# A change to a kernel

A Trainium2 kernel in raw Bass. Each change is traced through the code before it is run; then its result is given, and at the end why.

## The inputs

From the reference program:

~~~python
kernel_name = 'mk_adj_resnorm_d4_adj_r2_17e9ee'
~~~

The reference program's inputs, by name, type and shape:

~~~text
x: float32 [16, 512, 256]
adj: float32 [16, 512, 512]
L0_gnn_W1: float32 [256, 256]
L0_gnn_b1: float32 [256]
L0_gnn_W2: float32 [256, 256]
L0_gnn_b2: float32 [256]
L0_gnn_W3: float32 [256, 256]
L0_gnn_b3: float32 [256]
L1_gnn_W: float32 [256, 256]
L1_gnn_a: float32 [512, 1]
L2_gnn_W: float32 [256, 512]
L3_gnn_Wp: float32 [8, 256, 32]
L3_gnn_bp: float32 [8, 32]
L3_gnn_C: float32 [8, 32, 32]
~~~

## The kernel

This version passes the check below. Parts that the changes do not touch are left out, as marked.

~~~python
from contextlib import ExitStack
import concourse.bass as bass
from concourse import mybir
fp32 = mybir.dt.float32
f32r = mybir.dt.float32r
ALU = mybir.AluOpType
ACT = mybir.ActivationFunctionType
P = 128
NEG_INF = -9.0e15
ALPHA = 0.2
# ... lines 11 to 21 stand in the diff
        self.sem, self.names = sem, names
        self.place = {n: i + 1 for i, n in enumerate(names)}
        self.given = 0
    def at(self, name, graph):
        return graph * len(self.names) + self.place[name]
    def one(self, name):
        assert self.names[self.given % len(self.names)] == name, (name, self.names[self.given % len(self.names)])
        self.given += 1
        return 1
def build(nc, x, adj, W1, b1, W2, b2, W3, b3, gatW, gata, sageW, Wp, bp, C, out):
    B, N, F = x.shape
    T = N // P
    K = F // P
    H, _, DH = Wp.shape
    HT = P // DH
    with ExitStack() as ctx:
        def sb(name, shape, dt=fp32):
            return ctx.enter_context(nc.sbuf_tensor(name, shape, dt))
        def sem(name):
            return ctx.enter_context(nc.semaphore(name))
        adjN = sb("adjN", [P, T, N])
        adjF = [sb(f"adjF{i}", [P, T, N]) for i in range(2)]
        adjH = [sb(f"adjH{i}", [P, T, N], f32r) for i in range(2)]
        adjL = sb("adjL", [P, T, N], f32r)
        x0, x1, x2, x3 = (sb(f"x{i}", [P, T, F]) for i in range(4))
        xTH, xTL = sb("xTH", [P, K, N], f32r), sb("xTL", [P, K, N], f32r)
        sH, sL = sb("sH", [P, T, F], f32r), sb("sL", [P, T, F], f32r)
        E = sb("E", [P, T, N])
        pH, pL = sb("pH", [P, T, N], f32r), sb("pL", [P, T, N], f32r)
        zt_at = nc.sbuf_base
        zTH, zTL = sb("zTH", [P, K, N], f32r), sb("zTL", [P, K, N], f32r)
        A = sb("A", [P, T, F])
# ... lines 54 to 72 left out
        bias1, bias2, biasp = sb("bias1", [P, K]), sb("bias2", [P, K]), sb("biasp", [P, K])
        bias3 = sb("bias3", [P, 1, F])
        rawW = adjF[0][:].rearrange("p t n -> p (t n)").rearrange("p (w k f) -> p w k f", w=4, k=K)
        stage1 = adjF[1][:].rearrange("p t n -> p (t n)")
# ... lines 77 to 82 left out
        deg = [sb(f"deg{i}", [P, T]) for i in range(2)]
        rdeg = sb("rdeg", [P, T])
        wcol = sb("wcol", [P, T, 2])
        smax, nmax, ssum, rsum = (sb(n, [P, T]) for n in ("smax", "nmax", "ssum", "rsum"))
        stats = {s: sb(f"stats{s}", [P, T, 6]) for s in "FB"}
        mv = {s: sb(f"mv{s}", [P, T, 2]) for s in "FB"}
# ... lines 89 to 119 stand in the diff
        pool_turn, dve_turn = sem("pool_turn"), sem("dve_turn")
        raw_loaded, zeroed, w_split, w_moved, w_copied = (
            sem(n) for n in ("raw_loaded", "zeroed", "w_split", "w_moved", "w_copied"))
        RAW_LOADS = 4 + 1 + 1 + K + 3 + 1 + H
        SPREADS = 6 * 2
        SETUP_SPLITS = 15
        f_units = F_pe.names
        f_bank = {u: i % 3 for i, u in enumerate(f_units)}
        f_reader = {}
# ... lines 129 to 141 stand in the diff
            b_reader[u] = (B_act, u)
        b_reader["ag0"], b_reader["ag1"] = (B_dve, "u0"), (B_dve, "u1")
        def hold(eng, turn, events, name, graph):
            eng.wait_ge(events.sem, events.at(name, graph))
            eng.sem_inc(turn, 1)
        def f32(ap):
            return ap.bitcast(fp32)
        def walk(front, back, graph_f, graph_b):
            for step in ORDER:
                half, name = step.split(".", 1)
                if half == "F" and graph_f is not None:
                    front(name, graph_f[0], graph_f[1])
                if half == "B" and graph_b is not None:
                    back(name, graph_b[0], graph_b[1])
        def graphs(eng, front, back):
            walk(front, back, (0, 0), None)
# ... lines 158 to 164 left out
        def _(sp):
            def load_adj(b):
                sp.dma_start(adjN[:], adj[b].rearrange("(t p) m -> p t m", p=P)).then_inc(adj_loaded, 16)
            def load_x(b):
                sp.dma_start(x0[:], x[b].rearrange("(t p) f -> p t f", p=P)).then_inc(x_loaded, 16)
            for i, w in enumerate((W1, W2, W3, gatW)):
                sp.dma_start(rawW[:, i], w.rearrange("(k p) f -> p k f", p=P)).then_inc(raw_loaded, 16)
            sp.dma_start(rawSage, sageW.rearrange("(o p) f -> p o f", p=P)).then_inc(raw_loaded, 16)
            with nc.allow_non_contiguous_dma(reason="512 numbers, once"):
                sp.dma_start(rawaSK, gata.rearrange("(s p) o -> p (s o)", p=P)).then_inc(raw_loaded, 16)
            load_adj(0)
            load_x(0)
            for k in range(K):
                sp.dma_start(rawWp[:, k, :].rearrange("p (h j) -> p h j", j=DH),
                             Wp[:, k * P:(k + 1) * P, :].rearrange("h p j -> p h j")).then_inc(raw_loaded, 16)
            with nc.allow_non_contiguous_dma(reason="256 numbers each, once"):
                sp.dma_start(bias1[:], b1.rearrange("(k p) -> p k", p=P)).then_inc(raw_loaded, 16)
                sp.dma_start(bias2[:], b2.rearrange("(k p) -> p k", p=P)).then_inc(raw_loaded, 16)
                sp.dma_start(biasp[:], bp.rearrange("(k h) j -> (h j) k", k=K)).then_inc(raw_loaded, 16)
            sp.dma_start(bias3[:, 0, :], b3.rearrange("(o f) -> o f", o=1).broadcast_to([P, F])).then_inc(raw_loaded, 16)
            sp.wait_ge(zeroed, 1)
            for h in range(H):
                r = h % HT * DH
                sp.dma_start(rawC[r:r + DH, h // HT, r:r + DH], C[h]).then_inc(raw_loaded, 16)
            def front(name, b, p):
                if name == "s0.1":
# ... lines 191 to 198 stand in the diff
                    dst = rep[:].rearrange("p (k h) n -> p k h n", k=K)[s * DH:(s + 1) * DH, :, h, :]
                    sp.dma_start(f32(dst), f32(part[h * DH:(h + 1) * DH])).then_inc(heads_spread[h // 2], 16)
            def back(name, b, p):
                if name == "Xp1":
                    sp.wait_ge(B_dve.sem, B_dve.at("Xp1", b))
                    for h in (0, 1):
                        spread(repP, (XpH, XpL, XpH), h)
                if name == "Xc1":
                    sp.wait_ge(B_dve.sem, B_dve.at("Xc1", b))
                    for h in (0, 1):
                        spread(repC, (XcH, XcH, XcL), h)
# ... lines 210 to 217 stand in the diff
            with sp.Fori(1, B - 3, 2) as g:
                walk(front, back, (g + 1, 0), (g, 1))
                walk(front, back, (g + 2, 1), (g + 1, 0))
            last = B - 1
            def front_last(name, b, p):
                if b < last:
                    front(name, b, p)
            walk(front_last, back, (B - 2, 0), (B - 3, 1))
            walk(front_last, back, (B - 1, 1), (B - 2, 0))
            walk(front, back, None, (B - 1, 1))
            sp.wait_ge(out_stored, 16 * B)
            sp.sem_inc(pool_turn, 1)
        @block.gpsimd
        def _(pool):
            pool.memset(rawC, 0.0).then_inc(zeroed, 1)
            pool.memset(ident[:], 0.0).then_inc(zeroed, 1)
            pool.memset(mhalf[:], -0.5).then_inc(zeroed, 1)
            pool.wait_ge(zeroed, 3)
# ... lines 236 to 251 stand in the diff
                if name == "xT1":
                    pool.wait_ge(F_pe.sem, F_pe.at("xT1", b))
                    pool.tensor_tensor(x0[:], x0[:], bias3[:].broadcast_to([P, T, F]), ALU.add).then_inc(ev.sem, ev.one("xb"))
                if name == "aL":
# ... lines 256 to 282 stand in the diff
            def front(name, b, p):
                ev = F_act
                def psum(unit):
                    act.wait_ge(F_pe.sem, F_pe.at(unit, b))
# ... lines 287 to 293 stand in the diff
                        last.then_inc(ev.sem, ev.one("deg"))
                elif name[:2] in ("xT", "yT"):
                    k = int(name[2])
                    act.activation(xTH[:, k, :], psum(name)[:], ACT.Copy).then_inc(ev.sem, ev.one(name))
                elif name[0] == "s":
                    q = int(name[3])
                    act.activation(sH[:, 2 * q:2 * q + 2, :], psum(name)[:].rearrange("p (t f) -> p t f", t=2),
                                   ACT.Copy).then_inc(ev.sem, ev.one(name))
                elif name[:2] in ("a0", "a1"):
                    h = int(name[3])
                    if name == "a0.0":
                        act.wait_ge(ev.sem, ev.at("deg", b))
                    bank = psum(name)
                    if name[:2] == "a1":
# ... lines 308 to 313 stand in the diff
                elif name[0] == "z":
                    t = int(name[1])
                    bank = psum("bc")
                    if t == 0:
                        act.wait_ge(ev.sem, ev.at("wc", b))
                    act.activation(E[:, t, :], bank[:], ACT.Identity, bias=wcol[:, t, 1:2]).then_inc(ev.sem, ev.one(name))
                elif name[0] == "e":
                    t = int(name[1])
# ... lines 322 to 330 stand in the diff
                        last = act.activation(sH[:, t, :], bank[:, j * F:(j + 1) * F], ACT.Copy, scale=rsum[:, t:t + 1])
                    last.then_inc(ev.sem, ev.one(name))
                elif name[:2] == "at":
                    q = int(name[2])
                    act.activation(E[:, q, :], psum(name)[:], ACT.Relu, scale=-1.0).then_inc(ev.sem, ev.one(f"r{q}"))
                    act.wait_ge(ev.sem, ev.at(f"r{q}", b))
                    act.activation(E[:, q, :], E[:, q, :], ACT.Exp, scale=-1.0).then_inc(ev.sem, ev.one(name))
            def back(name, b, p):
                ev = B_act
                def psum(unit):
                    act.wait_ge(B_pe.sem, B_pe.at(unit, b))
                    return BB[:, b_bank[unit], :]
                if name[:2] in ("zT", "vT"):
                    k = int(name[2])
                    act.activation(zTH[:, k, :], psum(name), ACT.Copy).then_inc(ev.sem, ev.one(name))
                elif name[0] in "GA" or name[:2] == "Xn":
                    q = int(name[-1])
                    dst = {"G": gH, "A": A, "X": XpN}[name[0]]
                    act.activation(dst[:, 2 * q:2 * q + 2, :], psum(name).rearrange("p (t f) -> p t f", t=2),
                                   ACT.Copy).then_inc(ev.sem, ev.one(name))
                elif name[:2] == "Xp":
                    g = int(name[2])
                    act.activation(XpH[:, g, :], psum(name), ACT.Identity, bias=biasp[:, g:g + 1]).then_inc(ev.sem, ev.one(name))
                elif name[:2] == "Xc":
                    g = int(name[2])
                    act.activation(XcH[:, g, :], psum(name), ACT.Copy).then_inc(ev.sem, ev.one(name))
                elif name[0] == "S":
                    i = int(name[1])
                    for j in range(2):
# ... lines 360 to 369 stand in the diff
            act.wait_ge(w_split, SETUP_SPLITS)
            graphs(act, front, back)
        @block.vector
        def _(dve):
            done = [0]
            def split(hi, lo, whole):
                dve.tensor_copy(hi, whole).then_inc(w_split, 1)
                done[0] += 1
                dve.wait_ge(w_split, done[0])
                dve.tensor_tensor(lo, whole, f32(hi), ALU.subtract).then_inc(w_split, 1)
                done[0] += 1
# ... lines 381 to 384 left out
            split(wH[:], wL[:], rawW)
            split(wpH[:], wpL[:], rawWp)
            for part in range(2):
                for k in range(K):
                    if k == 0:
                        dve.wait_ge(w_moved, part + 1)
                    bank = FB[part][:, k * F:(k + 1) * F]
                    dve.tensor_copy(sgH[:, k, part * F:(part + 1) * F], bank).then_inc(w_copied, 1)
                dve.wait_ge(w_copied, 2 * part + 2)
                for k in range(K):
                    last = dve.tensor_tensor(sgL[:, k, part * F:(part + 1) * F], FB[part][:, k * F:(k + 1) * F],
# ... lines 396 to 399 left out
            split(cH[:], cL[:], FB[2][:, 0:K * P].rearrange("p (k f) -> p k f", k=K))
# ... lines 401 to 404 left out
            dve.tensor_copy(wa[:], BB[:, 1, 0:2 * K].rearrange("p (k s) -> p k s", k=K)).then_inc(w_split, 1)
            done[0] += 1
            dve.wait_ge(w_split, done[0])
# ... lines 408 to 427 stand in the diff
                    dve.wait_ge(F_act.sem, F_act.at(unit, b))
# ... lines 429 to 439 stand in the diff
                    q = int(name[3])
# ... lines 441 to 449 stand in the diff
                    rows = x0[:, 2 * q:2 * q + 2, :]
                    dve.wait_ge(F_pe.sem, F_pe.at(name, b))
                    if q == 0:
# ... lines 453 to 462 stand in the diff
                    dve.wait_ge(F_act.sem, F_act.at(name, b))
                    if t == 0:
                        dve.wait_ge(F_pool.sem, F_pool.at("mask", b))
                    dve.scalar_tensor_tensor(out=e, in0=e, scalar=ALPHA, in1=e, op0=ALU.mult, op1=ALU.max)\
                        .then_inc(ev.sem, ev.one(f"l{t}"))
                    hold(dve, dve_turn, ev, f"l{t}", b)
                    dve.tensor_tensor_reduce(out=e, in0=e, in1=f32(pH[:, t, :]), scale=1.0, scalar=-3.0e38, op0=ALU.add,
                                             op1=ALU.max, accum_out=smax[:, t:t + 1]).then_inc(ev.sem, ev.one(f"m{t}"))
                    dve.wait_ge(ev.sem, ev.at(f"m{t}", b))
# ... lines 472 to 490 stand in the diff
                elif name[:2] == "at":
                    q = int(name[2])
                    rows = x1[:, 2 * q:2 * q + 2, :]
                    dve.wait_ge(F_act.sem, F_act.at(name, b))
                    dve.scalar_tensor_tensor(out=E[:, q, :], in0=FB[f_bank[name]][:], scalar=0.0, in1=E[:, q, :],
                                             op0=ALU.max, op1=ALU.add).then_inc(ev.sem, ev.one(f"r{q}"))
# ... lines 497 to 512 stand in the diff
                ev = B_dve
                def low(dst, unit, hi):
                    dve.wait_ge(B_act.sem, B_act.at(unit, b))
                    bank = BB[:, b_bank[unit], :]
                    if len(dst.shape) == 3:
                        bank = bank.rearrange("p (t f) -> p t f", t=dst.shape[1])
                    dve.tensor_tensor(dst, bank, f32(hi), ALU.subtract).then_inc(ev.sem, ev.one(unit))
                if name == "zT0":
                    dve.wait_ge(F_act.sem, F_act.at("deg", b))
                    dve.tensor_scalar(rdeg[:], deg[p][:], DEG_EPS, None, ALU.max).then_inc(ev.sem, ev.one("rd0"))
                    dve.wait_ge(ev.sem, ev.at("rd0", b))
                    dve.reciprocal(rdeg[:], rdeg[:]).then_inc(ev.sem, ev.one("rdeg"))
                if name[:2] in ("zT", "vT"):
                    k = int(name[2])
                    low(zTL[:, k, :], name, zTH[:, k, :])
# ... lines 528 to 535 stand in the diff
                    for j in range(2):
                        t = 2 * q + j
                        last = dve.scalar_tensor_tensor(out=A[:, t, :], in0=bank[:, j * F:(j + 1) * F],
                                                        scalar=rdeg[:, t:t + 1], in1=A[:, t, :], op0=ALU.mult, op1=ALU.add)
                    last.then_inc(ev.sem, ev.one(f"u{q}"))
                    rows = x2[:, 2 * q:2 * q + 2, :]
# ... lines 542 to 551 stand in the diff
                    dve.scalar_tensor_tensor(out=XpL[:, g, :], in0=BB[:, b_bank[name], :], scalar=biasp[:, g:g + 1],
                                             in1=f32(XpH[:, g, :]), op0=ALU.add, op1=ALU.subtract)\
                        .then_inc(ev.sem, ev.one(name))
# ... lines 555 to 557 left out
                elif name[0] == "S":
                    i = int(name[1])
                    m = i % T
                    for j in range(2):
                        dve.wait_ge(B_pe.sem, B_pe.at(f"S{i}.{j}", b))
                        if i >= 2:
                            dve.wait_ge(B_pe.sem, B_pe.at(f"PV{i - 2}", b))
                        dve.tensor_tensor(attn[(2 * i + j) % 4][:], BB[:, 2 * j:2 * j + 2, :],
                                          adjF[p][:, m:m + 1, :].broadcast_to([P, 2, N]), ALU.mult)\
                            .then_inc(ev.sem, ev.one(f"S{i}.{j}"))
                elif name[0] == "T":
                    G = int(name[1])
                    dve.wait_ge(B_pe.sem, B_pe.at(name, b))
                    bank = BB[:, G, :].rearrange("p (t j k) -> p t j k", t=T, j=2)
                    for g in range(K):
                        f0 = g * P + G * 2 * DH
# ... lines 574 to 583 stand in the diff
            pe.wait_ge(zeroed, 4)
            pe.wait_ge(raw_loaded, 16 * RAW_LOADS)
            for part in range(2):
                for k in range(K):
                    for o in range(K):
                        last = pe.transpose(FB[part][:, k * F + o * P:k * F + (o + 1) * P],
                                            rawSage[:, o, part * F + k * P:part * F + (k + 1) * P], ident[:])
                last.then_inc(w_moved, 1)
            for g in range(K):
                last = pe.transpose(FB[2][:, g * P:(g + 1) * P], rawC[:, g, :], ident[:])
# ... lines 594 to 613 left out
            def front(name, b, p):
# ... lines 615 to 618 left out
                bank = FB[f_bank[name]]
                if u >= 3:
                    who, what = f_reader[f_units[u - 3]]
                    pe.wait_ge(who.sem, who.at(what, b))
                elif not (isinstance(b, int) and b == 0):
                    before = [v for v in f_units if f_bank[v] == f_bank[name]][-1]
                    who, what = f_reader[before]
# ... lines 626 to 628 left out
                if name[:2] == "aT":
# ... lines 630 to 632 left out
                    for n in tt:
                        last = pe.transpose(bank[:, n * P:(n + 1) * P], tile(adjN, n, m), ident[:])
                elif name[:2] in ("xT", "yT"):
                    k = int(name[2])
# ... lines 637 to 643 stand in the diff
                elif name[0] == "s" or name[:2] == "wh":
                    q = int(name[-1])
                    l = 3 if name[0] == "w" else int(name[1])
                    if q == 0 and l < 3:
                        pe.wait_ge(F_dve.sem, F_dve.at(("xT1", "a0.1", "a1.1")[l], b))
                    for j in range(2):
                        t = 2 * q + j
                        last = product(bank[:, j * F:(j + 1) * F],
                                       [((tile(xTH, k, t), tile(xTL, k, t)), (wH[:, l, k, :], wL[:, l, k, :])) for k in range(K)])
                elif name[:2] in ("a0", "a1"):
                    h = int(name[3])
                    if h == 0:
                        pe.wait_ge(F_dve.sem, F_dve.at(f"s{name[1]}.1", b))
                        if name[1] == "0":
                            pe.wait_ge(F_dve.sem, F_dve.at("aL2", b))
                            pe.wait_ge(F_pool.sem, F_pool.at("aL3", b))
                    last = product(bank[:], [((tile(sH, m, h), tile(sL, m, h)), (adjH[p][:, m, :], adjL[:, m, :])) for m in tt])
                elif name[:2] == "a2":
                    q = int(name[3])
                    if q == 0:
                        pe.wait_ge(F_dve.sem, F_dve.at("s2.1", b))
                    for j in range(2):
                        n = 2 * q + j
                        last = product(bank[:, j * F:(j + 1) * F],
                                       [((tile(adjH[p], m, n), tile(adjL, m, n)), (sH[:, m, :], sL[:, m, :])) for m in tt])
                elif name == "wc":
                    pe.wait_ge(F_dve.sem, F_dve.at("yT1", b))
                    for t in tt:
                        last = product(bank[:, 2 * t:2 * t + 2],
                                       [((tile(xTH, k, t), tile(xTL, k, t)), (waH[:, k, :], waL[:, k, :])) for k in range(K)])
                elif name == "bc":
                    last = product(bank[:], [((wbH[:, k, :], wbL[:, k, :]), (xTH[:, k, :], xTL[:, k, :])) for k in range(K)])
# ... lines 676 to 682 stand in the diff
                        last = product(bank[:, j * F:(j + 1) * F],
                                       [((tile(pH, t, s), tile(pL, t, s)), (sH[:, t, :], sL[:, t, :])) for t in tt])
                last.then_inc(ev.sem, ev.one(name))
            def back(name, b, p):
                ev = B_pe
                def tile(a, k, t):
                    return a[:, k, t * P:(t + 1) * P]
                if name in b_units:
                    u = b_units.index(name)
                    bank = BB[:, b_bank[name], :]
                    if u >= 4:
                        who, what = b_reader[b_units[u - 4]]
                        pe.wait_ge(who.sem, who.at(what, b))
                    elif not (isinstance(b, int) and b == 0):
                        what = ("T0", "T1", "S7.1", "S7.1")[u]
                        pe.wait_ge(B_dve.sem, B_dve.at(what, b - 1))
                if name[:2] in ("zT", "vT"):
# ... lines 700 to 708 stand in the diff
                elif name[0] in "GA":
                    q = int(name[1])
                    if name == "G0":
                        pe.wait_ge(B_dve.sem, B_dve.at("zT1", b))
                    c0 = F if name[0] == "G" else 0
                    for j in range(2):
                        t = 2 * q + j
                        last = product(bank[:, j * F:(j + 1) * F],
                                       [((tile(zTH, k, t), tile(zTL, k, t)), (sgH[:, k, c0:c0 + F], sgL[:, k, c0:c0 + F]))
                                        for k in range(K)])
                elif name[:2] == "ag":
                    q = int(name[2])
                    if q == 0:
                        pe.wait_ge(B_dve.sem, B_dve.at("G1", b))
# ... lines 723 to 726 left out
                elif name[:2] == "Xp":
                    g = int(name[2])
                    if g == 0:
                        pe.wait_ge(B_dve.sem, B_dve.at("vT1", b))
                    last = product(bank, [((wpH[:, k, g * P:(g + 1) * P], wpL[:, k, g * P:(g + 1) * P]),
                                           (zTH[:, k, :], zTL[:, k, :])) for k in range(K)])
                elif name[:2] == "Xc":
                    g = int(name[2])
                    if g == 0:
                        pe.wait_ge(B_dve.sem, B_dve.at("Xp1", b))
# ... lines 737 to 744 left out
                elif name[0] == "S":
                    i = int(name[1])
                    G, m = divmod(i, T)
                    for j in range(2):
# ... lines 749 to 751 left out
                        else:
                            pe.wait_ge(B_dve.sem, B_dve.at(f"S{i - 1}.{j}", b))
# ... lines 754 to 759 left out
                        last.then_inc(ev.sem, ev.one(f"S{i}.{j}"))
                elif name[:2] == "PV":
                    i = int(name[2])
                    G, m = divmod(i, T)
                    if i == 0:
                        pe.wait_ge(B_act.sem, B_act.at("Xn1", b))
                    if i == T:
                        pe.wait_ge(B_act.sem, B_act.at("PV0", b))
                    pe.wait_ge(B_act.sem, B_act.at(f"S{i}.1", b))
# ... lines 769 to 775 left out
                elif name[0] == "T":
                    G = int(name[1])
                    if G == 0:
                        pe.wait_ge(B_dve.sem, B_dve.at("S7.1", b))
                    pe.wait_ge(B_act.sem, B_act.at(f"PV{G}", b))
# ... lines 781 to 802 left out
~~~

## The check

Each version is built for the chip and then run in the instruction-level simulator with its race detector on. The run must end, and the outputs must be finite and agree with the reference within bounds. A version can fail by a data race, a semaphore race, a deadlock, NaN or inf, wrong values, a read of memory that it has not written, or a refusal by the build. The simulator fills memory that was never written with NaN and refuses most reads of bytes that still belong to an earlier tile. The race detector takes semaphore waits and drains, with what follows from them, as order. Queue order serves between TensorE's matmuls and transposes, except in the row-tile case below; on another engine it does not order a compute instruction's write after an earlier compute instruction's read, whatever the distance. It also counts as data races, when nothing orders them, two engines on one PSUM bank and 32-partition quadrant, reads included; two matmuls from different row tiles of one tiling mode into one bank and quadrant; and two Pool instructions in which different Q7 cores both read or both write the same 16 partitions, the cores being counted from each operand's start partition. A wait on an engine's compute instruction covers its earlier compute instructions. Most reads of SBUF or PSUM bytes last written under another tensor's name are refused, padding included.

## Change 1, to the kernel above

~~~diff
--- before.py
+++ after.py
@@ -11,11 +11,11 @@
 LN_EPS = 1e-5
 DEG_EPS = 1e-6
 ORDER = """
-F.aT0 F.aT1 B.zT0 B.zT1 F.aT2 F.aT3 F.xT0 F.xT1 B.G0 B.G1 F.s0.0 F.s0.1 B.A0 B.A1 B.ag0 B.ag1 F.aL B.ln3
-F.a0.0 F.a0.1 B.vT0 B.vT1 F.s1.0 F.s1.1 B.Xp0 B.Xp1 F.a1.0 B.Xc0 B.Xc1 F.a1.1 B.Xn0 B.Xn1
-F.s2.0 F.s2.1 B.S0 F.a2.0 B.S1 F.a2.1 B.PV0 F.ln1 B.S2 B.PV1 F.yT0 F.yT1 B.S3 B.PV2 F.wc F.bc
-F.z0 F.z1 B.S4 B.PV3 F.z2 F.z3 F.e0 F.e1 B.S5 B.PV4 F.e2 F.e3 F.wh0 F.wh1 B.S6 B.PV5 F.at0 B.S7 B.PV6 F.at1
-F.ln2 B.PV7 B.T0 B.T1 B.ln4
+F.aT0 F.aT1 F.aT2 F.aT3 F.xT0 F.xT1 F.s0.0 B.zT0 B.zT1 F.s0.1 B.G0 B.G1 B.ag0 B.ag1 F.aL B.A0 B.n3.0 B.A1 B.n3.1
+F.a0.0 F.a0.1 B.vT0 B.vT1 F.s1.0 B.Xp0 F.s1.1 B.Xp1 F.a1.0 B.Xc0 B.Xc1 F.a1.1 B.Xn0 B.Xn1
+F.s2.0 B.S0 F.s2.1 B.S1 F.a2.0 B.PV0 F.n1.0 B.S2 F.a2.1 B.PV1 F.n1.1 B.S3 B.PV2 F.yT0 F.yT1 B.S4 B.PV3 F.wc F.bc
+F.z0 F.z1 B.S5 B.PV4 F.z2 F.z3 F.e0 F.e1 F.wh0 F.wh1 F.e2 F.e3 B.S6 B.PV5 F.rs F.wv0 F.wv1 F.at0 F.n2.0 B.S7 B.PV6 F.at1 F.n2.1
+B.PV7 B.T0 B.T1 B.n4.0 B.n4.1
 """.split()
 class Events:
     def __init__(self, sem, names):
@@ -89,31 +89,75 @@
         veps = {s: sb(f"veps{s}", [P, T]) for s in "FB"}
         nmean = {s: sb(f"nmean{s}", [P, T]) for s in "FB"}
         rstd = {s: sb(f"rstd{s}", [P, T]) for s in "FB"}
-        shift = {s: sb(f"shift{s}", [P, T]) for s in "FB"}
         mhalf = sb("mhalf", [P, T])
         FB = [ctx.enter_context(nc.psum_tensor(f"FB{i}", [P, 512], fp32)) for i in range(3)]
         BB = ctx.enter_context(nc.psum_tensor("BB", [P, 4, 512], fp32))
         PV = ctx.enter_context(nc.psum_tensor("PVb", [P, 512], fp32))
         tt = range(T)
-        F_pe = Events(sem("front_pe"), "aT0 aT1 aT2 aT3 xT0 xT1 s0.0 s0.1 a0.0 a0.1 s1.0 s1.1 a1.0 a1.1 s2.0 s2.1 "
-                      "a2.0 a2.1 yT0 yT1 wc bc wh0 wh1 at0 at1".split())
-        F_act = Events(sem("front_act"), "aT0 aT1 aT2 aT3 deg xT0 xT1 s0.0 s0.1 a0.0 a0.1 s1.0 s1.1 a1.0 a1.1 "
-                       "s2.0 s2.1 yT0 yT1 wc z0 z1 z2 z3 e0 e1 e2 e3 wh0 wh1 r0 at0 r1 at1".split())
-        F_dve = Events(sem("front_dve"),
-                       "aH0 aH1 aH2 aH3 xT0 xT1 s0.0 s0.1 aL0 aL2 h0.0 a0.0 h0.1 a0.1 s1.0 s1.1 h1.0 a1.0 h1.1 a1.1 "
-                       "s2.0 s2.1 a2.0 a2.1 bn1 mv1 ve1 yT0 yT1 "
-                       "l0 m0 n0 l1 m1 n1 l2 m2 n2 l3 m3 n3 pH0 pL0 pH1 pH2 pL2 pH3 "
-                       "rs wh0 wh1 r0 at0 r1 at1 bn2 mv2 ve2".split())
-        F_pool = Events(sem("front_pool"), "xb aL1 aL3 mask rstd1 shift1 ln1 pL1 pL3 rstd2 shift2 ln2".split())
-        B_pe = Events(sem("back_pe"), "zT0 zT1 G0 G1 A0 A1 ag0 ag1 vT0 vT1 Xp0 Xp1 Xc0 Xc1 Xn0 Xn1 "
-                      "S0.0 S0.1 S1.0 S1.1 PV0 S2.0 S2.1 PV1 S3.0 S3.1 PV2 S4.0 S4.1 PV3 S5.0 S5.1 PV4 "
-                      "S6.0 S6.1 PV5 S7.0 S7.1 PV6 PV7 T0 T1".split())
-        B_act = Events(sem("back_act"), ("zT0 zT1 G0 G1 A0 A1 vT0 vT1 Xp0 Xp1 Xc0 Xc1 Xn0 Xn1 "
-                       "S0.0 S0.1 S1.0 S1.1 S2.0 S2.1 S3.0 S3.1 S4.0 S4.1 PV0 S5.0 S5.1 S6.0 S6.1 S7.0 S7.1 "
-                       "PV1").split())
-        B_dve = Events(sem("back_dve"), ("rd0 rdeg zT0 zT1 G0 G1 u0 ag0 u1 ag1 bn3 mv3 ve3 vT0 vT1 Xp0 Xp1 Xc0 Xc1 "
-                       + " ".join(f"S{i}.{j}" for i in range(8) for j in range(2)) + " T0 T1 bn4 mv4 ve4").split())
-        B_pool = Events(sem("back_pool"), "rstd3 shift3 ln3 rstd4 shift4 ln4".split())
+        def signals(half, engine, table):
+            steps = [s_[2:] for s_ in ORDER if s_[0] == half]
+            return Events(sem(f"{'front' if half == 'F' else 'back'}_{engine}"),
+                          [e for s_ in steps for e in table(s_)])
+        def kind(step):
+            return step.rstrip("0123456789").rstrip(".") if "." in step else step.rstrip("0123456789")
+        def f_pe_signals(s_):
+            return [s_] if kind(s_) in ("aT", "xT", "s0", "s1", "s2", "a0", "a1", "a2", "yT", "wc", "bc", "wh", "at") else []
+        def f_act_signals(s_):
+            k = kind(s_)
+            if k == "aT":
+                return [s_, "h" + s_] + (["deg"] if s_ == "aT3" else [])
+            if k in ("xT", "s0", "s1", "s2", "yT", "wc", "z", "wv"):
+                return [s_]
+            if k in ("a0", "a1"):
+                return [s_, "h" + s_]
+            if k == "e":
+                return [s_, "h" + s_]
+            return [f"r{s_[-1]}", s_] if k == "at" else []
+        def f_dve_signals(s_):
+            k = kind(s_)
+            if k in ("xT", "s0", "s1", "s2", "a0", "a1", "a2", "yT", "wv", "rs"):
+                return [s_]
+            if k == "aL":
+                return ["aL0", "aL2"]
+            if k in ("n1", "n2"):
+                return [x_ + s_[1:] for x_ in ("bn", "mv", "ve")]
+            if k == "z":
+                return [x_ + s_[1] for x_ in "lmn"]
+            if k == "e":
+                return [f"pL{s_[1]}"] if s_ in ("e0", "e2") else []
+            return [f"r{s_[-1]}", s_] if k == "at" else []
+        def f_pool_signals(s_):
+            return {"xT1": ["xb"], "aL": ["aL1", "aL3", "mask"], "e1": ["pL1"], "e3": ["pL3"]}.get(
+                s_, [f"rstd{s_[1:]}", f"ln{s_[1:]}"] if kind(s_) in ("n1", "n2") else [])
+        def b_pe_signals(s_):
+            k = kind(s_)
+            return [f"{s_}.{j}" for j in range(2)] if k == "S" else [] if k in ("n3", "n4") else [s_]
+        def b_act_signals(s_):
+            k = kind(s_)
+            if k == "S":
+                return [f"{s_}.{j}" for j in range(2)]
+            if k == "PV":
+                return {"PV3": ["PV0"], "PV7": ["PV1"]}.get(s_, [])
+            return [] if k in ("ag", "n3", "n4", "T") else [s_]
+        def b_dve_signals(s_):
+            k = kind(s_)
+            if k == "S":
+                return [f"{s_}.{j}" for j in range(2)]
+            if k in ("n3", "n4"):
+                return [x_ + s_[1:] for x_ in ("bn", "mv", "ve")]
+            if k == "ag":
+                return []
+            if k == "A":
+                return [f"u{s_[1]}", f"ag{s_[1]}"]
+            if k in ("PV", "Xn"):
+                return []
+            return (["rd0", "rdeg"] if s_ == "zT0" else []) + [s_]
+        def b_pool_signals(s_):
+            return [f"rstd{s_[1:]}", f"ln{s_[1:]}"] if kind(s_) in ("n3", "n4") else []
+        F_pe, F_act = signals("F", "pe", f_pe_signals), signals("F", "act", f_act_signals)
+        F_dve, F_pool = signals("F", "dve", f_dve_signals), signals("F", "pool", f_pool_signals)
+        B_pe, B_act = signals("B", "pe", b_pe_signals), signals("B", "act", b_act_signals)
+        B_dve, B_pool = signals("B", "dve", b_dve_signals), signals("B", "pool", b_pool_signals)
         adj_loaded, x_loaded = sem("adj_loaded"), sem("x_loaded")
         heads_spread = [sem("heads_spread01"), sem("heads_spread23")]
         out_stored = sem("out_stored")
@@ -129,13 +173,14 @@
         for u in f_units:
             f_reader[u] = (F_dve, u)
         for m in tt:
-            f_reader[f"aT{m}"] = (F_act, f"aT{m}")
+            f_reader[f"aT{m}"] = (F_act, f"haT{m}")
         for l in range(2):
             for h in range(K):
                 f_reader[f"a{l}.{h}"] = (F_act, f"a{l}.{h}")
+        f_reader["wh0"], f_reader["wh1"] = (F_dve, "wv0"), (F_dve, "wv1")
         f_reader["wc"], f_reader["bc"] = (F_act, "wc"), (F_act, "z3")
         f_reader["at0"], f_reader["at1"] = (F_dve, "r0"), (F_dve, "r1")
-        b_units = B_pe.names[:16]
+        b_units = [n for n in B_pe.names if n[0] not in "SPT"]
         b_bank = {u: i % 4 for i, u in enumerate(b_units)}
         b_reader = {u: (B_dve, u) for u in b_units}
         for u in ("A0", "A1", "Xn0", "Xn1"):
@@ -191,8 +236,8 @@
                     sp.wait_ge(F_pe.sem, F_pe.at("aT3", b))
                     sp.wait_ge(F_act.sem, F_act.at("deg", b))
                     load_adj(b + 1)
-                if name == "ln1":
-                    sp.wait_ge(F_pool.sem, F_pool.at("ln1", b))
+                if name == "n1.1":
+                    sp.wait_ge(F_pool.sem, F_pool.at("ln1.1", b))
                     load_x(b + 1)
             def spread(rep, slots, h):
                 for s, part in enumerate(slots):
@@ -210,8 +255,8 @@
                     for h in (2, 3):
                         spread(repP, (XpH, XpL, XpH), h)
                         spread(repC, (XcH, XcH, XcL), h)
-                if name == "ln4":
-                    sp.wait_ge(B_pool.sem, B_pool.at("ln4", b))
+                if name == "n4.1":
+                    sp.wait_ge(B_pool.sem, B_pool.at("ln4.1", b))
                     sp.dma_start(out[b].rearrange("(t p) f -> p t f", p=P), x3[:]).then_inc(out_stored, 16)
             walk(front, back, (0, 0), None)
             walk(front, back, (1, 1), (0, 0))
@@ -236,16 +281,17 @@
             pool.affine_select(out=ident[:], in_=ident[:], compare_op=ALU.not_equal, fill=1.0, base=0,
                                pattern=[[-1, P]], channel_multiplier=1).then_inc(zeroed, 1)
             pool.wait_ge(raw_loaded, 16 * RAW_LOADS)
-            def norm(ev, s, i, src, dst, b):
+            def norm(ev, s, step, src, dst, b):
+                i, q = step[1:], int(step[-1])
                 vec = F_dve if s == "F" else B_dve
+                half = slice(2 * q, 2 * q + 2)
                 pool.wait_ge(vec.sem, vec.at(f"ve{i}", b))
-                pool.tensor_tensor(rstd[s][:], veps[s][:], mhalf[:], ALU.pow).then_inc(ev.sem, ev.one(f"rstd{i}"))
-                pool.wait_ge(ev.sem, ev.at(f"rstd{i}", b))
-                pool.tensor_tensor(shift[s][:], nmean[s][:], rstd[s][:], ALU.mult).then_inc(ev.sem, ev.one(f"shift{i}"))
-                hold(pool, pool_turn, ev, f"shift{i}", b)
-                for t in tt:
-                    last = pool.tensor_scalar(dst[:, t, :], src[:, t, :], rstd[s][:, t:t + 1], shift[s][:, t:t + 1],
-                                              ALU.mult, ALU.add)
+                pool.tensor_tensor(rstd[s][:, half], veps[s][:, half], mhalf[:, half], ALU.pow)\
+                    .then_inc(ev.sem, ev.one(f"rstd{i}"))
+                hold(pool, pool_turn, ev, f"rstd{i}", b)
+                for t in (2 * q, 2 * q + 1):
+                    last = pool.tensor_scalar(dst[:, t, :], src[:, t, :], nmean[s][:, t:t + 1], rstd[s][:, t:t + 1],
+                                              ALU.add, ALU.mult)
                 last.then_inc(ev.sem, ev.one(f"ln{i}"))
             def front(name, b, p):
                 ev = F_pool
@@ -256,27 +302,27 @@
                     if not (isinstance(b, int) and b == 0):
                         pool.wait_ge(B_pe.sem, B_pe.at("ag1", b - 1))
                     for m in (1, 3):
-                        pool.wait_ge(F_dve.sem, F_dve.at(f"aH{m}", b))
+                        pool.wait_ge(F_act.sem, F_act.at(f"haT{m}", b))
                         pool.tensor_tensor(adjL[:, m, :], adjF[p][:, m, :], f32(adjH[p][:, m, :]),
                                            ALU.subtract).then_inc(ev.sem, ev.one(f"aL{m}"))
                     for t in tt:
                         last = pool.tensor_scalar(pH[:, t, :], adjF[p][:, t, :], 0.5, NEG_INF, ALU.is_le, ALU.mult)
                     last.then_inc(ev.sem, ev.one("mask"))
-                if name == "ln1":
-                    norm(ev, "F", 1, x0, x1, b)
+                if name[:2] == "n1":
+                    norm(ev, "F", name, x0, x1, b)
                 if name in ("e1", "e3"):
                     t = int(name[1])
-                    pool.wait_ge(F_dve.sem, F_dve.at(f"pH{t}", b))
+                    pool.wait_ge(F_act.sem, F_act.at(f"he{t}", b))
                     pool.tensor_tensor(pL[:, t, :], E[:, t, :], f32(pH[:, t, :]), ALU.subtract).then_inc(ev.sem, ev.one(f"pL{t}"))
-                if name == "ln2":
-                    norm(ev, "F", 2, x1, x2, b)
+                if name[:2] == "n2":
+                    norm(ev, "F", name, x1, x2, b)
             def back(name, b, p):
-                if name == "ln3":
-                    if not (isinstance(b, int) and b == 0):
+                if name[:2] == "n3":
+                    if not (isinstance(b, int) and b == 0) and name == "n3.0":
                         pool.wait_ge(out_stored, 16 * b)
-                    norm(B_pool, "B", 3, x2, x3, b)
-                if name == "ln4":
-                    norm(B_pool, "B", 4, x3, x3, b)
+                    norm(B_pool, "B", name, x2, x3, b)
+                if name[:2] == "n4":
+                    norm(B_pool, "B", name, x3, x3, b)
             graphs(pool, front, back)
         @block.scalar
         def _(act):
@@ -287,7 +333,9 @@
                     return FB[f_bank[unit]]
                 if name[:2] == "aT":
                     m = int(name[2])
-                    act.activation(adjF[p][:, m, :], psum(name)[:], ACT.Copy).then_inc(ev.sem, ev.one(name))
+                    bank = psum(name)
+                    act.activation(adjF[p][:, m, :], bank[:], ACT.Copy).then_inc(ev.sem, ev.one(name))
+                    act.activation(adjH[p][:, m, :], bank[:], ACT.Copy).then_inc(ev.sem, ev.one("h" + name))
                     if name == "aT3":
                         for n in tt:
                             last = act.activation(E[:, n, :], adjN[:, n, :], ACT.Copy, accum_out=deg[p][:, n:n + 1])
@@ -308,6 +356,8 @@
                         act.wait_ge(F_dve.sem, F_dve.at(f"a0.{h}", b))
                     act.activation(E[:, h, :], bank[:], ACT.Relu, bias=(bias1, bias2)[int(name[1])][:, h:h + 1])\
                         .then_inc(ev.sem, ev.one(name))
+                    act.wait_ge(ev.sem, ev.at(name, b))
+                    act.activation(xTH[:, h, :], E[:, h, :], ACT.Copy).then_inc(ev.sem, ev.one("h" + name))
                 elif name == "wc":
                     act.activation(wcol[:], psum("wc")[:, 0:2 * T].rearrange("p (t c) -> p t c", c=2), ACT.Copy)\
                         .then_inc(ev.sem, ev.one("wc"))
@@ -322,9 +372,11 @@
                     act.wait_ge(F_dve.sem, F_dve.at(f"n{t}", b))
                     act.activation(E[:, t, :], E[:, t, :], ACT.Exp, bias=nmax[:, t:t + 1],
                                    accum_out=ssum[:, t:t + 1]).then_inc(ev.sem, ev.one(name))
-                elif name[:2] == "wh":
+                    act.wait_ge(ev.sem, ev.at(name, b))
+                    act.activation(pH[:, t, :], E[:, t, :], ACT.Copy).then_inc(ev.sem, ev.one("h" + name))
+                elif name[:2] == "wv":
                     q = int(name[2])
-                    bank = psum(name)
+                    bank = psum(f"wh{q}")
                     act.wait_ge(F_dve.sem, F_dve.at("rs", b))
                     for j in range(2):
                         t = 2 * q + j
@@ -360,10 +412,8 @@
                         act.wait_ge(B_dve.sem, B_dve.at(f"S{i}.{j}", b))
                         a = attn[(2 * i + j) % 4]
                         act.activation(a[:], a[:], ACT.Tanh).then_inc(ev.sem, ev.one(f"S{i}.{j}"))
-                    if i == 4:
-                        relu_out(0, b)
-                elif name == "PV7":
-                    relu_out(1, b)
+                if name in ("PV3", "PV7"):
+                    relu_out(int(name == "PV7"), b)
             def relu_out(G, b):
                 act.wait_ge(B_pe.sem, B_pe.at(("PV3", "PV7")[G], b))
                 act.activation(pvR[:, G, :], PV[:], ACT.Relu).then_inc(B_act.sem, B_act.one(f"PV{G}"))
@@ -408,20 +458,23 @@
             split(waH[:], waL[:], wa[:])
             split(wbH[:], wbL[:], wa[:, :, 0:1].broadcast_to([P, K, P]))
             assert done[0] == SETUP_SPLITS, done[0]
-            def stats_of(s, x_, tiles):
+            def moments(ev, s, step, rows, written, b):
+                i, q = step[1:], int(step[-1])
+                tiles = (2 * q, 2 * q + 1)
+                half = slice(2 * q, 2 * q + 2)
+                dve.wait_ge(ev.sem, ev.at(written, b))
                 for t in tiles:
-                    last = dve.bn_stats(stats[s][:, t, :], x_[:, t, :])
-                return last
-            def moments(ev, s, i, b):
+                    last = dve.bn_stats(stats[s][:, t, :], rows[:, t, :])
+                last.then_inc(ev.sem, ev.one(f"bn{i}"))
                 hold(dve, dve_turn, ev, f"bn{i}", b)
-                for t in tt:
+                for t in tiles:
                     last = dve.bn_aggr(mv[s][:, t, :], stats[s][:, t, :])
                 last.then_inc(ev.sem, ev.one(f"mv{i}"))
-                if i == 3 and not (isinstance(b, int) and b == 0):
-                    dve.wait_ge(B_pool.sem, B_pool.at("shift4", b - 1))
+                if step[:2] == "n3" and not (isinstance(b, int) and b == 0):
+                    dve.wait_ge(B_pool.sem, B_pool.at(f"ln4.{q}", b - 1))
                 dve.wait_ge(ev.sem, ev.at(f"mv{i}", b))
-                dve.tensor_scalar(veps[s][:], mv[s][:, :, 1], LN_EPS, None, ALU.add)
-                dve.tensor_scalar(nmean[s][:], mv[s][:, :, 0], -1.0, None, ALU.mult).then_inc(ev.sem, ev.one(f"ve{i}"))
+                dve.tensor_scalar(veps[s][:, half], mv[s][:, half, 1], LN_EPS, None, ALU.add)
+                dve.tensor_scalar(nmean[s][:, half], mv[s][:, half, 0], -1.0, None, ALU.mult).then_inc(ev.sem, ev.one(f"ve{i}"))
             def front(name, b, p):
                 ev = F_dve
                 def low(dst, unit, hi, name_=None):
@@ -429,11 +482,7 @@
                     dve.tensor_tensor(dst, FB[f_bank[unit]][:].rearrange("p (t f) -> p t f", t=dst.shape[1])
                                       if len(dst.shape) == 3 else FB[f_bank[unit]][:], f32(hi),
                                       ALU.subtract).then_inc(ev.sem, ev.one(unit))
-                if name[:2] == "aT":
-                    m = int(name[2])
-                    dve.wait_ge(F_act.sem, F_act.at(name, b))
-                    dve.tensor_copy(adjH[p][:, m, :], adjF[p][:, m, :]).then_inc(ev.sem, ev.one(f"aH{m}"))
-                elif name[:2] in ("xT", "yT"):
+                if name[:2] in ("xT", "yT"):
                     k = int(name[2])
                     low(xTL[:, k, :], name, xTH[:, k, :])
                 elif name[0] == "s":
@@ -441,9 +490,7 @@
                     low(sL[:, 2 * q:2 * q + 2, :], name, sH[:, 2 * q:2 * q + 2, :])
                 elif name[:2] in ("a0", "a1"):
                     h = int(name[3])
-                    dve.wait_ge(F_act.sem, F_act.at(name, b))
-                    dve.tensor_copy(xTH[:, h, :], E[:, h, :]).then_inc(ev.sem, ev.one("h" + name[1:]))
-                    dve.wait_ge(ev.sem, ev.at("h" + name[1:], b))
+                    dve.wait_ge(F_act.sem, F_act.at("h" + name, b))
                     dve.tensor_tensor(xTL[:, h, :], E[:, h, :], f32(xTH[:, h, :]), ALU.subtract).then_inc(ev.sem, ev.one(name))
                 elif name[:2] == "a2":
                     q = int(name[3])
@@ -453,10 +500,8 @@
                         dve.wait_ge(F_pool.sem, F_pool.at("xb", b))
                     dve.tensor_tensor(rows, FB[f_bank[name]][:].rearrange("p (t f) -> p t f", t=2), rows, ALU.add)\
                         .then_inc(ev.sem, ev.one(name))
-                elif name == "ln1":
-                    dve.wait_ge(ev.sem, ev.at("a2.1", b))
-                    stats_of("F", x0, tt).then_inc(ev.sem, ev.one("bn1"))
-                    moments(ev, "F", 1, b)
+                elif name[:2] == "n1":
+                    moments(ev, "F", name, x0, f"a2.{name[-1]}", b)
                 elif name[0] == "z":
                     t = int(name[1])
                     e = E[:, t, :]
@@ -472,19 +517,19 @@
                     dve.tensor_scalar(nmax[:, t:t + 1], smax[:, t:t + 1], -1.0, None, ALU.mult).then_inc(ev.sem, ev.one(f"n{t}"))
                 elif name[0] == "e":
                     t = int(name[1])
-                    dve.wait_ge(F_act.sem, F_act.at(name, b))
-                    dve.tensor_copy(pH[:, t, :], E[:, t, :]).then_inc(ev.sem, ev.one(f"pH{t}"))
                     if t % 2 == 0:
-                        dve.wait_ge(ev.sem, ev.at(f"pH{t}", b))
+                        dve.wait_ge(F_act.sem, F_act.at("h" + name, b))
                         dve.tensor_tensor(pL[:, t, :], E[:, t, :], f32(pH[:, t, :]), ALU.subtract).then_inc(ev.sem, ev.one(f"pL{t}"))
-                    if t == T - 1:
+                elif name == "rs":
+                    if True:
+                        dve.wait_ge(F_act.sem, F_act.at("e3", b))
                         dve.reciprocal(rsum[:], ssum[:]).then_inc(ev.sem, ev.one("rs"))
-                elif name[:2] == "wh":
+                elif name[:2] == "wv":
                     q = int(name[2])
                     dve.wait_ge(F_act.sem, F_act.at(name, b))
                     for j in range(2):
                         t = 2 * q + j
-                        last = dve.scalar_tensor_tensor(out=sL[:, t, :], in0=FB[f_bank[name]][:, j * F:(j + 1) * F],
+                        last = dve.scalar_tensor_tensor(out=sL[:, t, :], in0=FB[f_bank[f"wh{q}"]][:, j * F:(j + 1) * F],
                                                         scalar=rsum[:, t:t + 1], in1=f32(sH[:, t, :]),
                                                         op0=ALU.mult, op1=ALU.subtract)
                     last.then_inc(ev.sem, ev.one(name))
@@ -497,16 +542,13 @@
                     dve.wait_ge(ev.sem, ev.at(f"r{q}", b))
                     dve.scalar_tensor_tensor(out=rows, in0=E[:, q, :].rearrange("p (t f) -> p t f", t=2), scalar=-1.0,
                                              in1=rows, op0=ALU.add, op1=ALU.add).then_inc(ev.sem, ev.one(name))
-                elif name == "ln2":
-                    dve.wait_ge(ev.sem, ev.at("at1", b))
-                    stats_of("F", x1, tt).then_inc(ev.sem, ev.one("bn2"))
-                    moments(ev, "F", 2, b)
+                elif name[:2] == "n2":
+                    moments(ev, "F", name, x1, f"at{name[-1]}", b)
                 elif name == "aL":
                     if not (isinstance(b, int) and b == 0):
                         dve.wait_ge(B_pe.sem, B_pe.at("ag1", b - 1))
                     for m in (0, 2):
-                        if m == 0:
-                            dve.wait_ge(ev.sem, ev.at("aH3", b))
+                        dve.wait_ge(F_act.sem, F_act.at(f"haT{m}", b))
                         dve.tensor_tensor(adjL[:, m, :], adjF[p][:, m, :], f32(adjH[p][:, m, :]), ALU.subtract)\
                             .then_inc(ev.sem, ev.one(f"aL{m}"))
             def back(name, b, p):
@@ -528,8 +570,9 @@
                 elif name[0] == "G":
                     q = int(name[1])
                     low(gL[:, 2 * q:2 * q + 2, :], name, gH[:, 2 * q:2 * q + 2, :])
-                elif name[:2] == "ag":
-                    q = int(name[2])
+                elif name in ("A0", "A1"):
+                    q = int(name[1])
+                    name = f"ag{q}"
                     bank = BB[:, b_bank[name], :]
                     dve.wait_ge(B_act.sem, B_act.at(f"A{q}", b))
                     dve.wait_ge(B_pe.sem, B_pe.at(name, b))
@@ -542,10 +585,8 @@
                     dve.wait_ge(ev.sem, ev.at(f"u{q}", b))
                     dve.scalar_tensor_tensor(out=rows, in0=A[:, 2 * q:2 * q + 2, :], scalar=0.0, in1=rows,
                                              op0=ALU.max, op1=ALU.add).then_inc(ev.sem, ev.one(name))
-                elif name == "ln3":
-                    dve.wait_ge(ev.sem, ev.at("ag1", b))
-                    stats_of("B", x2, tt).then_inc(ev.sem, ev.one("bn3"))
-                    moments(ev, "B", 3, b)
+                elif name[:2] == "n3":
+                    moments(ev, "B", name, x2, f"ag{name[-1]}", b)
                 elif name[:2] == "Xp":
                     g = int(name[2])
                     dve.wait_ge(B_act.sem, B_act.at(name, b))
@@ -574,10 +615,8 @@
                         rows = x3[:, :, f0:f0 + 2 * DH].rearrange("p t (j d) -> p t j d", j=2)
                         last = dve.tensor_tensor(rows, bank[:, :, :, g * DH:(g + 1) * DH], rows, ALU.add)
                     last.then_inc(ev.sem, ev.one(name))
-                elif name == "ln4":
-                    dve.wait_ge(ev.sem, ev.at("T1", b))
-                    stats_of("B", x3, tt).then_inc(ev.sem, ev.one("bn4"))
-                    moments(ev, "B", 4, b)
+                elif name[:2] == "n4":
+                    moments(ev, "B", name, x3, "T1", b)
             graphs(dve, front, back)
         @block.tensor
         def _(pe):
@@ -637,7 +676,7 @@
                     if k == 0 and name[0] == "x":
                         pe.wait_ge(x_loaded, 16 * b + 16)
                     if k == 0 and name[0] == "y":
-                        pe.wait_ge(F_pool.sem, F_pool.at("ln1", b))
+                        pe.wait_ge(F_pool.sem, F_pool.at("ln1.1", b))
                     src = x0 if name[0] == "x" else x1
                     for n in tt:
                         last = pe.transpose(bank[:, n * P:(n + 1) * P], tile(src, n, k), ident[:])
@@ -676,7 +715,7 @@
                 elif name[:2] == "at":
                     q = int(name[2])
                     if q == 0:
-                        pe.wait_ge(F_dve.sem, F_dve.at("wh1", b))
+                        pe.wait_ge(F_dve.sem, F_dve.at("wv1", b))
                         pe.wait_ge(F_pool.sem, F_pool.at("pL3", b))
                     for j in range(2):
                         s = 2 * q + j
@@ -700,9 +739,9 @@
                     k = int(name[2])
                     if k == 0:
                         if name[0] == "z":
-                            pe.wait_ge(F_pool.sem, F_pool.at("ln2", b))
+                            pe.wait_ge(F_pool.sem, F_pool.at("ln2.1", b))
                         else:
-                            pe.wait_ge(B_pool.sem, B_pool.at("ln3", b))
+                            pe.wait_ge(B_pool.sem, B_pool.at("ln3.1", b))
                     src = x2 if name[0] == "z" else x3
                     for n in tt:
                         last = pe.transpose(bank[:, n * P:(n + 1) * P], tile(src, n, k), ident[:])
~~~

### Trace

1. The hunks, in order.
- ORDER: front `aT2..xT1, s0.0` move ahead of `B.zT0`; ag goes before A; norms split into halves; `rs`, `wv0`, `wv1` become steps.
- Event lists are generated from ORDER; `shift` is dropped.
- Readers: `haT{m}` for aT, `wv` for wh, and `b_units` by filter.
- SP: waits on `ln1.1` and `ln4.1`.
- Pool: `norm` by halves, waits on `haT` and `he`.
- ACT: writes adjH, xTH and pH itself ("h" events); relu_out moves to PV3/PV7.
- DVE: `moments` by halves, the copies are removed, `rs` and `wv` are added, and the ag arithmetic sits in step A.
- PE: waits are renamed.

2. Do the generated lists match what each engine issues? For `aT3`, ACT gives aT3, haT3, deg, and the table gives `[s_, "h" + s_] + ["deg"]`. For A0, DVE gives u0, ag0, as in the table. Relu gives PV0 at step PV3 and PV1 at PV7, also as in the table. `e2` gives pL2 on DVE; pool gives pL1 and pL3. `kind("n1.0")` is "n1". The name assertions close this.

3. Front banks. The unit order is unchanged, so aT0, aT3, s0.0 use bank 0, and at the end bc uses 0, wh0 1, wh1 2, at0 0, at1 1. ACT now reads each aT bank twice, and the reader is `haT{m}`, the second read. at1 reuses the bank of wh0 and waits for F_dve wv0, which follows ACT wv0. The next graph's aT0, aT1, aT2 wait for r0, r1 and wv1. This closes.

4. Back banks. The order is zT0 zT1 G0 G1 ag0 ag1 A0 A1 vT0 vT1 Xp0 Xp1 Xc0 Xc1 Xn0 Xn1. Thus ag uses banks 0 and 1, and A uses 2 and 3. vT0 waits for u0, the DVE read of ag0. Xp0 waits for B_act A0. Xn ends on 2 and 3, as before. The next graph waits T0, T1, S7.1, S7.1. No bank is reused early.

5. ACT writing adjH[p]. The last readers of that half are ag of graph b-2 on PE. ACT has run relu_out(1) of b-2, which waits for B_pe PV7, after ag1. DVE's S7.1 read of adjF[p] was awaited before tanh. DVE and pool reads of adjH[p] in aL were awaited by PE at a0.0. This closes.

6. xTH and pH written by ACT. `xTH[:, 0, :]` at ha0.0 follows psum("a0.0"), which is later on PE than s0.1. pH[t] is written after ACT waits n{t}, and n{t} follows a wait on m{t}, the mask's reader. PE reaches at0 after wv1 and pL3: wv1 follows he0 and he2 through DVE's pL steps, and pL3 follows he3. E rewritten by a1.h waits for F_dve a0.h, which waited on ha0.h. This closes.

7. Norm halves. For n3, `dve.wait_ge(B_pool.sem, B_pool.at(f"ln4.{q}", b - 1))` guards veps and nmean. n4 follows PE vT0, which waits ln3.1. n2 follows yT0, which waits ln1.1. The formula (x - mean) * rstd comes from `ALU.add, ALU.mult` with nmean first. Values are right.

8. E at the graph boundary. ACT at aT3 runs `act.activation(E[:, n, :], adjN[:, n, :], ACT.Copy, accum_out=...)` for n = 0..3 with no wait of its own. The last use of E in the previous graph is DVE's at1: `in0=E[:, q, :]...` with q = 1, issued after `dve.wait_ge(ev.sem, ev.at("r1", b))`. Is that read ordered before the write of `E[:, 1, :]`?
 - Old order: `F.aT0 F.aT1 B.zT0 B.zT1 F.aT2 F.aT3`. ACT did zT0 of graph b-1 first. It waits for PE zT0, PE waits for ln2, pool for ve2, and DVE's ve2 came after at1. That chain covered the read.
 - New order: all four aT steps precede `B.zT0`, so the chain comes after the write.

9. Can another chain serve? Take graph 1 after graph 0. ACT's own waits up to deg are F_pe aT0..aT3 of graph 1. PE's waits behind them:
 - aT0: bank 0, last unit at0, reader r0 of graph 0.
 - aT1: bank 1, last unit at1, reader `(F_dve, "r1")`. r1 comes just before at1 on DVE and does not cover it.
 - aT2: bank 2, wh1, so wv1 of graph 0, earlier still.
 - aT3: F_act haT0 of graph 1.
 - adj_loaded: SP issues load_adj(1) after aT3 and deg of graph 0, long before at1.
 In the omitted lines after `who, what = f_reader[before]`, the wait for that reader is implied; nothing printed suggests a wait on at1.

10. Do later graphs differ? For graph 2, between front at1 of graph 1 and aT3 of graph 2, ACT does relu_out(1), waiting PE PV7, which waits B_act S7.1. PE does T0 and T1, waiting B_dve S7.1 and B_act PV. DVE's S7 is before at1 in its queue. DVE's own T0 comes after at1, but PE awaits that only at zT0, after aT3. So the hole stays in every pair. `E[:, 0, :]` is safe, since at0 precedes r1.

11. Could timing hide it? DVE needs only r1 done and then reads; ACT must wait for transposes. The values may therefore be right, yet the detector counts semaphore order, and none joins these two accesses. The Trainium skill's overview says the engines run in parallel and synchronise only through semaphores.

12. Remaining places. A0 on DVE waits B_act A0 and B_pe ag0, both issued without needing DVE past G1. The wv steps wait rs, and rs waits e3, which precedes them. No cycle appears. adjL in aL waits ag1 of b-1, which PE reaches before F.aL. x0's load waits ln1.1, which follows ln1.0. No second fault is met.

13. Weighing: banks, counts, halves and the new ACT copies close. The write of `E[:, 1, :]` by deg of graph 1 against DVE's at1 read in graph 0 has lost its order through the move of `B.zT0` behind `F.aT3`. It is missing on every schedule, and a data race report is the expected first failure.

Verdict before the run: it fails with a data race (chance of passing: 6 in 100).

### Result

The version failed with a data race.

~~~text
RaceCondition: Single-core race (core 0)
WRITE(E) without proper synchronization with prior op READ(E) which is DVE instruction #84, but this WRITE is only synchronized with DVE instructions through #83.
Prior Instruction I-1870 : DVE TensorScalarPtr wait:S[front_dve]>=47 out=[dt.float32@x1_set+512:[[1024, 128], [1, 512]]] in=[dt.float32@E_set+512:[[2048, 128], [1, 512]], -1, dt.float32@x1_set+512:[[1024, 128], [1, 512]]] op0=AluOpType.add reverse0=False op1=AluOpType.add reverse1=False apply_transpose=False is_tensor_scalar_addr=False is_scalar_tensor_tensor=True is_tensor_tensor_scan=False negate_second_output=False  update:S[front_dve]++1
Current Instruction I-859 : ACT Activation out=[dt.float32@E_set+512:[[2048, 128], [1, 512]], dt.float32@deg1_set+1:[[4, 128], [1, 1]]] in=[dt.float32@adjN_set+512:[[2048, 128], [1, 512]], 0, 1, 0] func=ActivationFunctionType.Copy 
~~~

## Trying a fix

Steps 8 to 10 found this fault: DVE instruction #84, waiting front_dve>=47, is at1's E read; ACT's Activation writing E at +512 and deg1 is the n = 1 copy in aT3. ACT is ordered only through #83, r1. An explicit ACT wait on the previous graph's at1 must precede the deg copies.

~~~diff
--- before.py
+++ after.py
@@ -338,4 +338,6 @@
                     act.activation(adjH[p][:, m, :], bank[:], ACT.Copy).then_inc(ev.sem, ev.one("h" + name))
                     if name == "aT3":
+                        if not (isinstance(b, int) and b == 0):
+                            act.wait_ge(F_dve.sem, F_dve.at("at1", b - 1))
                         for n in tt:
                             last = act.activation(E[:, n, :], adjN[:, n, :], ACT.Copy, accum_out=deg[p][:, n:n + 1])
~~~

The wait orders both at0 and at1 reads before all four deg writes, and the new ORDER stays. DVE issues at1 in the preceding walk and needs nothing from the next aT3, so no cycle arises. The next increment on front_dve, bn2.1, follows DVE's own wait on at1, so it is ordered after the counted ones. No event count changes. The remaining risk is a second race that the first report hid, perhaps in left-out lines. Chance of passing: 82 in 100.

The patched version passed the check.

The passing run confirms the cause and the added wait. It cures the fault: at1's read of E now comes before the degree copies, as the program needs. The whole new ORDER stays. ACT gives up starting those copies of the next graph, and what it issues after them, before DVE's at1 is done. The wait stands before all four copies, though only the n = 1 copy lacked its order. The check reports no other place that needs mending. The patched version was not run on a chip.

## Why change 1 failed

The starting kernel ran `B.zT0 B.zT1` before `F.aT2 F.aT3`. ACT's zT0 waited for PE, PE for `ln2`, pool for ve2, and DVE's ve2 came after at1. That chain protected the degree copies.

The rule is the check's: semaphore waits and drains count as order. The Trainium skill's overview likewise says engines run in parallel and synchronise only through semaphores, so the hazard exists on a chip as well. Whether the transposes' delay would hide it there is not run.

The trace in hindsight. The forecast before the run was right. Step 8 found the overwritten `E[:, 1, :]` and the lost zT0 chain, and step 9 decided it by showing that aT1 waits only for r1, one event short of at1.

Step 9 leaned on left-out lines after `who, what = f_reader[before]`; "through #83" agrees with its reading. With that one wait added the version passed, so the check finds no second fault in the lists, banks, halved norms or new ACT copies. Step 11's doubt about the values stays open, not run.

To carry over. When a step order is rearranged across overlapped graphs, recheck each scratch buffer's first write in the next graph against its last use on each engine in the previous one. A wait on a PSUM bank's reader may stop one instruction short of the SBUF read that follows it.
